# A change to a kernel

A Trainium2 kernel in raw Bass. Each change is traced through the code before it is run; then its result is given, and at the end why.

## The inputs

From the reference program:

~~~python
kernel_name = 'mk_adj_preln_d2_adj_r2_5b7474'
_drawn_inputs = setup_inputs
def setup_inputs(seed: int=0):
    np.random.seed(seed)
    _w = jnp.asarray
    def _rec_inputs():
        import jax
        import jax.numpy as jnp
        _gk = jax.random.key(seed)
        x = -0.000929 + 1 * jax.random.normal(jax.random.fold_in(_gk, 1), (4096, 128), jnp.float32)
        _w = (1.0 + jnp.arange(4096, dtype=jnp.float32)) ** (-0.5)
        _w = _w / _w.mean()
        _pij = jnp.clip(0.000976562 * _w[:, None] * _w[None, :], 0.0, 1.0)
        _a = jax.random.uniform(jax.random.fold_in(_gk, 2), (4096, 4096)) < _pij
        adj = _a.astype(jnp.int32)
        return (x, adj)
    x, adj = _rec_inputs()
    def _L0_gnn_setup():
        import jax, jax.numpy as jnp
        import numpy as np
        NEG_INF = -9000000000000000.0
        ALPHA = 0.2
        key = jax.random.key(seed)
        k1, k2, k3, k4 = jax.random.split(key, 4)
        N, F_IN, H, D = (4096, 128, 4, 32)
        h = jax.random.normal(k1, (N, F_IN), dtype=jnp.float32)
        adj = jax.random.randint(k2, (N, N), 0, 2, dtype=jnp.int32)
        W = jax.random.normal(k3, (F_IN, H * D), dtype=jnp.float32) * (1.0 / np.sqrt(F_IN))
        a = jax.random.normal(k4, (1, H, 2 * D), dtype=jnp.float32)
        return {'h': h, 'adj': adj, 'W': W, 'a': a}
    _L0_gnn_all = _L0_gnn_setup()
    _L0_gnn_in = {k: v for k, v in _L0_gnn_all.items() if k in ('W', 'a')}
    del _L0_gnn_all
    def _L1_gnn_setup():
        import jax, jax.numpy as jnp
        import numpy as np
        from jax import lax
        N = 4096
        D = 128
        CHUNK = 128
        key = jax.random.key(seed)
        k1, k2 = jax.random.split(key)
        x = jax.random.normal(k1, (N, D), dtype=jnp.float32)
        adj = jax.random.randint(k2, (N, N), 0, 2, dtype=jnp.int32)
        return {'x': x, 'adj': adj}
    _L1_gnn_all = _L1_gnn_setup()
    _L1_gnn_in = {k: v for k, v in _L1_gnn_all.items() if k in ()}
    del _L1_gnn_all
    return {'x': x, 'adj': adj, 'L0_gnn_W': _L0_gnn_in['W'], 'L0_gnn_a': _L0_gnn_in['a']}
def setup_inputs(seed=0):
    import zlib
    import numpy as np
    out = dict(_drawn_inputs(seed))
    spreads = {}
    factors = {}
    for name, (base, spread) in spreads.items():
        noise = np.random.default_rng([zlib.crc32(name.encode()), seed]).standard_normal(out[name].shape)
        drawn = base * np.exp(spread * noise) if base else spread * noise
        out[name] = jnp.asarray(drawn.astype(out[name].dtype))
    for name, factor in factors.items():
        out[name] = (out[name] * factor).astype(out[name].dtype)
    return out
~~~

## The kernel

This version passes the check below. Parts that the changes do not touch are left out, as marked.

~~~python
import itertools
from contextlib import ExitStack
import concourse.bass as bass
from concourse import mybir
F32 = mybir.dt.float32
I32 = mybir.dt.int32
I16 = mybir.dt.int16
BF16 = mybir.dt.bfloat16
F16 = mybir.dt.float16
ALU = mybir.AluOpType
ACT = mybir.ActivationFunctionType
AX = mybir.AxisListType.X
P = 128
# ... lines 14 to 23 left out
def general_path(nc, x, adj, W, a, out):
    N, D = x.shape
    H = a.shape[1]
    HD = a.shape[2] // 2
    T = N // P
# ... lines 29 to 33 left out
    with ExitStack() as top:
        def sb(name, shape, dt=F32):
            return top.enter_context(nc.sbuf_tensor(name, shape, dt))
        ps = top.enter_context(nc.psum_tensor("ps", [P, 8, 512], F32))
# ... lines 38 to 42 left out
        xs = sb("xs", [P, T, D])
# ... lines 44 to 56 left out
        hp = sb("hp", [P, D])
        pooled = sb("pooled", [P, 8])
        def layernorm(tag, load_x):
            with ExitStack() as ctx:
# ... lines 61 to 69 left out
                def _(sp):
                    if load_x:
                        sp.dma_start(wx[:, 0:D], W).then_inc(w_in, 16)
                        sp.dma_start(abc[:, :], a.rearrange("o h k -> o (h k)").broadcast_to([P, 2 * D])).then_inc(w_in, 16)
                        sp.dma_start(xs[:, :, :], x_v).then_inc(x_in, 16)
# ... lines 75 to 162 left out
        def dense_attention():
            with ExitStack() as ctx:
# ... lines 165 to 178 left out
                def _(dve):
                    nc.vector.memset(hp[:, :], 0.0).then_inc(tile_done, 1)
                    dve.wait_ge(tile_done, 1)
                    with dve.Fori(0, T) as t:
# ... lines 183 to 186 left out
                        for h in range(H):
# ... lines 188 to 196 left out
                            ch.step(nc.vector.tensor_scalar(hp[:, h * HD:(h + 1) * HD], ps[:, 4, 0:HD], rinv[:, h:h + 1], None, ALU.mult))
                        xt = xs[:, bass.ds(t, 1), :].rearrange("p o d -> p (o d)")
                        nc.vector.tensor_scalar(u[:, 0:D], hp[:, :], 0.0, None, ALU.min).then_inc(elu_in, 1)
                        dve.wait_ge(elu_out, t + 1)
                        ch.step(nc.vector.scalar_tensor_tensor(out=u[:, 0:D], in0=hp[:, :], scalar=0.0, in1=u[:, D:2 * D], op0=ALU.max, op1=ALU.add))
                        ch.step(nc.vector.tensor_scalar(u[:, 0:D], u[:, 0:D], -1.0, None, ALU.add))
                        ch.step(nc.vector.tensor_scalar(hp[:, :], xt, 1.0, None, ALU.mult))
                        ch.step(nc.vector.tensor_tensor(hp[:, :], hp[:, :], u[:, 0:D], ALU.add))
                        nc.vector.tensor_scalar(xt, hp[:, :], 1.0, None, ALU.mult).then_inc(tile_done, 1)
                        dve.wait_ge(tile_done, t + 2)
                @block.scalar
                def _(act):
                    with act.Fori(0, T) as t:
                        for h in range(H):
                            act.wait_ge(e_ready, t * H + h + 1)
                            nc.scalar.activation(u[:, :], u[:, :], ACT.Exp, bias=nmax[:, h:h + 1],
# ... lines 213 to 218 left out
                        nc.scalar.activation(u[:, D:2 * D], u[:, 0:D], ACT.Exp).then_inc(elu_out, 1)
# ... lines 220 to 243 left out
        def dense_max():
            with ExitStack() as ctx:
# ... lines 246 to 253 left out
                def _(sp):
                    with sp.Fori(0, N // NB) as i:
                        for b in range(NB):
                            sp.wait_ge(copied, i * NB + NB)
                            sp.dma_start(tb[:, b, :].bitcast(I32), adj[bass.ds(i * NB + b, 1), :].broadcast_to([P, N])).then_inc(mask_in[b], 16)
# ... lines 259 to 262 left out
                def _(dve):
                    nc.vector.memset(pooled[:, 0:NB], 0.0).then_inc(copied, NB)
                    dve.wait_ge(copied, NB)
                    with dve.Fori(0, N // NB) as i:
                        for b in range(NB):
                            dve.wait_ge(mask_in[b], i * 16 + 16)
                            nc.vector.memset(pooled[:, NB:NB + 1], 0.0)
                            nc.vector.tensor_tensor_reduce(out=u[:, :], in0=hT[:, :], in1=tb[:, b, :].bitcast(I32), scale=1.0, scalar=0.0,
# ... lines 271 to 274 left out
                    for t in range(T):
                        dve.wait_ge(tr_done, t + 1)
                        nc.vector.tensor_tensor(hn[:, t, :], ps[:, t % 4, 0:D], xs[:, t, :], ALU.add).then_inc(summed, 1)
# ... lines 278 to 289 left out
def tile_rows(table, t0, t1):
    pieces = []
    for a, b, strided in ROW_GROUPS:
        lo, hi = max(a, t0), min(b, t1)
        if lo < hi:
            rows = table[a * P:b * P, :].rearrange("(p g) d -> p g d" if strided else "(g p) d -> p g d", p=P)
            pieces.append((slice(lo, hi), rows[:, lo - a:hi - a, :]))
    return pieces
def edge_batches(tiles):
# ... lines 299 to 302 left out
    hubs = [(0, r, 8, 32, 4, 3) for r in range(8)]
    cuts = [1, 2, 4, 7, 10, 16, 22, 28, tiles]
    return [hubs[0:4], hubs[4:8]] + [[unit(t) for t in range(a, b)] for a, b in zip(cuts, cuts[1:])]
# ... lines 306 to 309 left out
BITS = 8
BIG = 1e30
WORD = 2.0 ** -25
class Plan:
    def __init__(self, tiles):
        self.batches = edge_batches(tiles)
        self.units = [u for b in self.batches for u in b]
        self.n, self.nb = len(self.units), len(self.batches)
        self.unit0, self.size, self.at, self.block0, self.free_after = [], [], [], [], []
# ... lines 319 to 321 left out
        for k, batch in enumerate(self.batches):
            size = sum(u[5] for u in batch)
            self.unit0.append(un)
            un += len(batch)
            self.size.append(size)
            self.block0.append(n)
            offs = [sum(u[5] for u in batch[:j]) for j in range(len(batch))]
# ... lines 329 to 343 stand in the diff
            for u in batch:
                self.word_at.append(at)
                at += 8 * u[4]
            self.word_room = max(self.word_room, at)
        self.blocks = n
        self.last = [max(i for i in range(self.n) if self.units[i][0] == t) for t in range(tiles)]
        self.batch_of_unit = [k for k, b in enumerate(self.batches) for _ in b]
    def steps(self, k):
        u = self.batches[min(k, self.nb - 1)][0]
        return u[3] // sublist(u) - 1
    def wide(self, k):
        return self.batches[min(k, self.nb - 1)][0][3] + 7 + self.steps(k)
    def third(self, k, heads):
        batch = self.batches[k]
        return heads if batch[0][2] == 1 and self.size[k] * (self.wide(k) + heads) + len(batch) <= 512 else 0
    def whole(self, k):
        return [] if k == 0 or not 0 <= k < self.nb else [0, 1] if k == 1 else [k]
    def tiles(self, k):
        return sorted({u[0] for j in self.whole(k) for u in self.batches[j]})
def edge_path(nc, x, adj, W, a, out, top, missed):
    N, D = x.shape
    H = a.shape[1]
    HD = a.shape[2] // 2
    T = N // P
    WX = D + 2 * H
    C = N // BITS
    plan = Plan(T)
    RING = plan.ring
    NV, NB, NBT = plan.n, plan.blocks, plan.nb
# ... lines 373 to 378 left out
    ps = top.enter_context(nc.psum_tensor("psf", [P, 8, 512], F32))
# ... lines 380 to 382 left out
    xs = sb("xsf", [P, T, D])
    idx = sb("idx", [P, NB], I32)
# ... lines 385 to 388 left out
    adjt = sb("adjf", [P, NA, N // 2], I32)
    flags = adjt[:, :, :].rearrange("p a n -> p (a n)").bitcast(BF16)[:, 0:NB * P]
    keep_table = nc.dram_tensor("keep_table", [NB, P], BF16).ap()
    def edge_attention():
      with ExitStack() as ctx:
        def sbl(name, shape, dt=F32):
            return ctx.enter_context(nc.sbuf_tensor(name, shape, dt))
        def sem(name):
            return ctx.enter_context(nc.semaphore(name))
        U = max(len(b) for b in plan.batches)
        XW = max(len(b) * (plan.wide(k) + plan.third(k, H)) for k, b in enumerate(plan.batches))
        SK = max(sum(u[5] for u in b) * b[0][3] for b in plan.batches)
        UK = max(len(b) * b[0][3] for b in plan.batches)
        SIZE = max(plan.size)
# ... lines 403 to 405 left out
        near = sbl("near", [P, SIZE * P], F16)
# ... lines 407 to 413 left out
        packw = sbl("packw", [P, BITS, P], F16)
# ... lines 415 to 418 left out
        maskk = sbl("maskk", [P, BITS], I32)
        qpos = sbl("qpos", [P, MAXB])
        rown = sbl("rown", [P, 1])
        X = sbl("X", [P, 2, XW])
        Xb = sbl("Xb", [P, 2, XW], BF16)
        s3 = sbl("s3", [P, 3, T, H], BF16)
# ... lines 425 to 431 stand in the diff
        part = sbl("part", [P, max(len(b) * b[0][4] for b in plan.batches)])
        place = sbl("place", [P, max(plan.size[k] * max(1, plan.steps(k)) for k in range(plan.nb))])
        slot_q = sbl("slot_q", [P, SIZE])
        eq = sbl("eq", [P, 2, SK], BF16)
        sq = sbl("sq", [P, RING, H])
        jq = sbl("jq", [P, 3, SIZE])
        e = sbl("e", [P, 24, H])
        SCANNED = max(plan.size[2:])
        HALO = 32
        LINE = P + 2 * HALO
        assert max(b[0][3] for b in plan.batches[2:]) <= HALO and SCANNED * H <= P
# ... lines 443 to 445 left out
        upto = sbl("upto", [SCANNED * H, LINE])
        mline = sbl("mline", [SCANNED * H, LINE])
# ... lines 448 to 454 stand in the diff
        mrem = sbl("mrem", [P, U, H])
        m3 = sbl("m3", [P, 2, U, 3, H], BF16)
# ... lines 457 to 460 left out
        ag = sbl("ag", [P, 2, U, D + H])
        den = sbl("den", [P, U, H])
# ... lines 463 to 469 stand in the diff
        agg = sbl("agg", [P, T, 2])
        veps = sbl("veps", [P, T])
# ... lines 472 to 499 left out
        hp_ready, ex_ready, var1_ready, rstd1_ready = sem("hp_ready"), sem("ex_ready"), sem("var1_ready"), sem("rstd1_ready")
        h1_ready, h1_stored = sem("h1_ready"), sem("h1_stored")
# ... lines 502 to 504 left out
        for k in range(NBT):
            oq_n.append(oq_n[-1] + -(-plan.size[k] // 8) + (k >= 2))
        gat_need, tot = [], [0, 0]
        for k in range(NBT):
            tot[k % 2] += 16 * plan.size[k]
            gat_need.append(tot[k % 2])
        NWH = sum(len(tile_rows(wh_table, t, t + 4)) for t in range(0, T, 4))
        POINTS = 4
        FLAGS = [(0, plan.block0[NBT - 2]), (plan.block0[NBT - 2], NB)]
        POOL_LN = T // 8 - 1
        NCONST = 1 + BITS + 8 + 1
        TAKE = [1, 4, 4, 3, 3, 4, 4, 4]
        TAKE += [T - 1 - sum(TAKE)]
        def taken(k, j):
            if k < 0:
                return plan.last[0] + 1
            part = (TAKE[k] * (j + 1) // POINTS if k else TAKE[0] if j >= 0 else 0) if k < len(TAKE) else 0
            tiles = sum(TAKE[:k]) + part
# ... lines 523 to 528 stand in the diff
        @block.sync
        def _(sp):
            sp.dma_start(wx[:, 0:D], W).then_inc(w_in, 16)
# ... lines 532 to 538 left out
            for c in range(4):
                for ts, rows in tile_rows(x, c * T // 4, (c + 1) * T // 4):
                    sp.dma_start(xs[:, ts, :], rows).then_inc(x_in[c], 16)
# ... lines 542 to 546 left out
            line = keep_table.rearrange("(o n) e -> o (n e)", o=1)
            loads = 0
            for f, (lo, hi) in enumerate(FLAGS):
# ... lines 550 to 552 left out
                for c in range(lo, hi, 30):
                    d = min(c + 30, hi)
                    sp.dma_start(flags[:, c * P:d * P], line[:, c * P:d * P].broadcast_to([P, (d - c) * P])).then_inc(flags_in, 16)
# ... lines 556 to 558 left out
        def _(pool):
# ... lines 560 to 564 left out
            for k in range(BITS):
# ... lines 566 to 587 left out
            for c in range(4):
                g = slice(c * T // 4, (c + 1) * T // 4)
                pool.wait_ge(var0_ready, c + 1)
                for t in range(c * T // 4, c * T // 4 + POOL_LN):
                    last = nc.gpsimd.tensor_scalar(hn[:, t, :], xs[:, t, :], agg[:, t, 0:1], 0.0, ALU.subtract, ALU.max)
                last.then_inc(c0_pool, 1)
                nc.gpsimd.tensor_tensor(rstd[:, g], veps[:, g], half[:, g], ALU.pow).then_inc(rstd0_ready, 1)
            for g in range(1, T // 4):
                pool.wait_ge(whx_ready, 4 * g + 4)
                nc.gpsimd.tensor_tensor(whsum, whx[:, 0:4, 0:D] if g == 1 else whsum, whx[:, 4 * g:4 * g + 4, 0:D], ALU.add
                                        ).then_inc(summed, 1)
# ... lines 599 to 607 stand in the diff
                if k < NBT:
                    pool.wait_ge(idx_ready, k + 1)
                    if plan.free_after[k] >= 0:
# ... lines 611 to 617 stand in the diff
                        if b == 12 and 2 < k < NBT - 1:
                            pool.wait_ge(sel_done, k + 2)
                        if b == 12 and k == NBT - 1:
# ... lines 621 to 625 left out
        def _(act):
# ... lines 627 to 657 left out
                    summed_to += 1
                    sum_words(summed_to)
            def diagonals(k):
# ... lines 661 to 669 stand in the diff
                    at, B = plan.off[k][u] * P, plan.batches[k][u][5]
                    act.wait_ge(mid_ready, k + 1)
                    if k:
                        act.wait_ge(r_ready, plan.unit0[k])
                    nc.scalar.activation(near[:, at:at + B * P], iota2[:, 0:B * P], ACT.Abs, bias=mid[:, u:u + 1],
                                         scale=per_n[:, u:u + 1]).then_inc(near_ready, 1)
            def one_hots(k):
                for j in range(0, plan.size[k], 8):
                    nb = min(8, plan.size[k] - j)
# ... lines 679 to 681 left out
                    nc.scalar.copy(OQ[:, plan.at[k] + j:plan.at[k] + j + nb, :],
                                   ps[:, 5 - 2 * ((oq_n[k] + j // 8) % 2), :].bitcast(BF16)[:, 0:nb * P].rearrange("p (b q) -> p b q", q=P)
                                   ).then_inc(oq_ready, 1)
            def stops_out(k):
                if k >= 2:
                    n, R = oq_n[k + 1] - 1, plan.size[k] * H
# ... lines 688 to 693 left out
            def exponentials(k):
                for j in plan.whole(k):
                    act.wait_ge(d_ready, j + 1)
                    bl = slice(plan.at[j], plan.at[j] + plan.size[j])
                    nc.scalar.activation(G[:, bl, D:D + H], dq[:, bl, :], ACT.Exp).then_inc(p_ready, 1)
            def elus(k):
# ... lines 700 to 706 stand in the diff
                    if k - 2 >= 1:
                        act.wait_ge(hp_ready, k - 2)
                    nc.scalar.copy(ag[:, k % 2, j, :], ps[:, 6 + t % 2, 0:D + H]).then_inc(ag_ready, 1)
            def h1_out(f):
                tl = plan.tiles(f)
                if tl:
                    act.wait_ge(rstd1_ready, f)
# ... lines 714 to 720 stand in the diff
                        if f == NBT - 1:
                            if j < len(tl) // 2:
                                act.wait_ge(above_mean, j + 1)
                                nc.scalar.activation(rows_h[:, j, :], rows_h[:, j, :], ACT.Copy, scale=rstd[:, t:t + 1]).then_inc(last_h1_ready, 1)
                        else:
                            nc.scalar.activation(rows_h[:, j, :], xs[:, t, :], ACT.Relu, bias=bias[:, t:t + 1],
                                                 scale=rstd[:, t:t + 1]).then_inc(h1_ready, 1)
                    if f == NBT - 1:
                        act.wait_ge(last_h1_ready, len(tl))
                    else:
                        act.wait_ge(h1_ready, tl[-1] + 1)
                    (_, rows), = tile_rows(h1_table, tl[0], tl[-1] + 1)
                    act.dma_start(rows, rows_h).then_inc(h1_stored, 16)
            sum_words_to(words_done(-1, POINTS - 1))
            for k in range(NBT + 1):
                if k in (NBT - 1, NBT):
                    f = k - NBT + 1
                    act.wait_ge(keep_turned, f + 1)
                    nb = FLAGS[f][1] - FLAGS[f][0]
# ... lines 740 to 746 stand in the diff
                    exponentials(k - 2)
                if k < NBT:
                    one_hots(k)
                sum_words_to(words_done(k, 1))
                if k == 1:
                    act.wait_ge(wh_stored, 16 * NWH)
                    act.wait_ge(mean_done, 1)
                    nc.scalar.copy(mwh[:, 0:D], ps[:, 7, 0:D]).then_inc(mean_ready, 1)
# ... lines 755 to 765 stand in the diff
            sums_out(NBT - 1, slice(0, 2))
            elus(NBT - 2)
            sums_out(NBT - 1, slice(2, None))
            h1_out(NBT - 3)
            elus(NBT - 1)
            h1_out(NBT - 2)
            h1_out(NBT - 1)
            act.wait_ge(h1_stored, 16 * (NBT - 1))
        @block.tensor
        def _(pe):
            def pack(t):
# ... lines 777 to 779 left out
                for k in range(BITS):
# ... lines 781 to 793 left out
            for g in range(T // 4 + 1):
# ... lines 795 to 812 left out
                if g == 2:
                    pe.wait_ge(consts, NCONST)
                    pe.wait_ge(packw_ready, BITS + 1)
# ... lines 816 to 819 left out
            def pack_to(last):
                nonlocal packs
                while packs < last:
                    packs += 1
                    pack(packs)
            def offsets(k):
                nu, K = len(plan.batches[k]), plan.batches[k][0][3]
                pe.wait_ge(x_ready, k + 1)
                if k:
                    pe.wait_ge(sel_read, k)
                Xk = X[:, k % 2, 0:nu * plan.wide(k)].rearrange("p (u w) -> p u w", u=nu)
                nc.tensor.matmul(ps[:, 2, 512 - nu:512], tri[:, :], Xk[:, :, K + 1], start=True, stop=True).then_inc(off_done, 1)
            def max_back(k):
                if 2 <= k < NBT:
                    R = plan.size[k] * H
                    pe.wait_ge(mline_ready, k - 1)
                    nc.tensor.transpose(ps[:, 4, 3 * P:3 * P + R], mline[0:R, HALO:HALO + P], ident[0:R, 0:R]).then_inc(mline_done, 1)
                elif plan.whole(k):
                    pe.wait_ge(max_ready, k)
                    nblk = 0
                    for j in plan.whole(k):
                        for u, unit in enumerate(plan.batches[j]):
# ... lines 842 to 847 left out
            def select(k):
                W_, two = plan.wide(k), plan.third(k, H)
                WT = W_ + two
                pe.wait_ge(xb_ready, k + 1)
                for u, unit in enumerate(plan.batches[k]):
# ... lines 853 to 867 left out
            def turn(k):
                for j in range(0, plan.size[k], 8):
# ... lines 870 to 872 left out
                    for b in range(j, min(j + 8, plan.size[k])):
# ... lines 874 to 881 left out
            def end_lines(k):
                if k >= 2:
                    n, S = oq_n[k + 1] - 1, plan.size[k]
# ... lines 885 to 890 left out
            def score_lines(k):
                S = plan.size[k]
                pe.wait_ge(lr_ready, k - 1)
                to_lines(ps[0:S * H, 4, 0:3 * P], ee[:, k % 2, :, :], S, ident).then_inc(lines_done, 1)
            def scores_by_row(j):
                if j >= 2:
                    return score_lines(j)
                Kj = plan.batches[j][0][3]
                pe.wait_ge(e2_ready, j + 1)
                pe.wait_ge(oq_ready, oq_n[j + 1])
                for u, unit in enumerate(plan.batches[j]):
                    for b in range(unit[5]):
                        o = plan.off[j][u] + b
                        last = nc.tensor.matmul(ps[:, 4, u * Kj * H:(u + 1) * Kj * H], OQ[:, plan.at[j] + o, :],
                                                E2[:, o * Kj * H:(o + 1) * Kj * H], start=(b == 0), stop=(b == unit[5] - 1))
                last.then_inc(rowe_done, 1)
            def aggregate(k, part=slice(None)):
                tl = plan.tiles(k)
                if tl:
                    pe.wait_ge(oq_ready, oq_n[k] + -(-plan.size[k] // 8))
                for t in tl[part]:
                    pe.wait_ge(g_ready, t + 1)
                    if t >= 2:
                        pe.wait_ge(ag_ready, t - 1)
                    blocks = [plan.at[j] + plan.off[j][u] + b for j in plan.whole(k)
                              for u, unit in enumerate(plan.batches[j]) if unit[0] == t for b in range(unit[5])]
                    for n, b in enumerate(blocks):
                        nc.tensor.matmul(ps[:, 6 + t % 2, 0:D + H], OQ[:, b, :], G[:, b, 0:D + H], start=(n == 0), stop=False)
                    if t == 0:
# ... lines 920 to 926 stand in the diff
                pe.wait_ge(keep_ready, f + 1)
                pe.wait_ge(words_summed, T - 1)
                nc.tensor.transpose(ps[0:hi - lo, 0, :].bitcast(BF16)[:, f * P:(f + 1) * P], keep[:, lo:hi], identb[:, :]).then_inc(keep_turned, 1)
# ... lines 930 to 943 stand in the diff
                    means()
                pack_to(words_free(k, 0))
                pack_to(words_free(k, 1))
                if k == NBT:
                    aggregate(k - 2, slice(0, 3))
                    scores_by_row(k - 1)
                    aggregate(k - 2, slice(3, 5))
# ... lines 951 to 962 stand in the diff
            step = ch.step
            V = nc.vector
# ... lines 965 to 970 left out
            def apart(ins):
                n = mark(ins)
                yield
                need(n)
            def together(*stages):
                stages = list(stages)
                while stages:
                    stages = [st for st in stages if next(st, True) is None]
# ... lines 979 to 981 left out
            for k in range(BITS):
# ... lines 983 to 994 left out
            for c in range(4):
                dve.wait_ge(x_in[c], 16 * len(tile_rows(x, c * T // 4, (c + 1) * T // 4)))
                ts = range(c * T // 4, (c + 1) * T // 4)
                for t in ts:
                    n = mark(V.bn_stats(stats[:, t % 8, :], xs[:, t, :]))
# ... lines 1000 to 1005 left out
                for t in ts[POOL_LN:]:
                    last = V.tensor_scalar(hn[:, t, :], xs[:, t, :], agg[:, t, 0:1], 0.0, ALU.subtract, ALU.max)
# ... lines 1008 to 1022 left out
            def extract(k):
# ... lines 1024 to 1047 left out
                yield from apart(V.tensor_scalar(wi[:, 0:nu * K].rearrange("p (u k) -> p u k", u=nu), src, 1.0 / WORD, None, ALU.mult))
                cnd = cand[:, 0:nu * K * BITS]
                yield from apart(V.tensor_tensor(cnd.rearrange("p (k b) -> p k b", b=BITS), spread(wi[:, 0:nu * K], nu * K, BITS),
                                     maskk[:, :].rearrange("p (o k) -> p o k", o=1).broadcast_to([P, nu * K, BITS]), ALU.bitwise_and))
# ... lines 1052 to 1056 left out
                for q in range(0, M, 8):
                    for u, m in lists:
                        n = mark(V.max(Xk[:, u, m + q:m + q + 8], cnd[:, (u * K + m) * BITS:(u * K + m + M) * BITS]))
                    if q + 8 < M:
                        for i, (u, m) in enumerate(lists):
                            yield
                            need(n - len(lists) + 1 + i)
                            c = slice((u * K + m) * BITS, (u * K + m + M) * BITS)
# ... lines 1065 to 1070 left out
                yield from apart(V.tensor_scalar(vk, Xk[:, :, 0:K], float(C), None, ALU.is_ge))
                mark(V.tensor_copy(Xk[:, :, K + 2], rown[:, :].broadcast_to([P, nu])))
                if steps:
                    cg = part[:, 0:nu * (steps + 1)].rearrange("p (u g) -> p u g", u=nu)
                    yield from apart(V.tensor_reduce(cg, vk.rearrange("p u (g m) -> p u g m", m=M), AX, ALU.add))
# ... lines 1076 to 1079 left out
            def rows_of_edges(k):
                batch = plan.batches[k]
                nu, K = len(batch), batch[0][3]
                wide, two = plan.wide(k), plan.third(k, H)
# ... lines 1084 to 1109 left out
                if plan.free_after[k] >= 0:
                    dve.wait_ge(agg_done, plan.tiles(plan.free_after[k])[-1] + 1)
                yield
                need(n)
                yield from apart(V.tensor_copy(Xh[0][:, :, 0:own], Xk[:, :, 0:own]))
                V.tensor_tensor(Xh[1][:, :, 0:own], Xk[:, :, 0:own], Xh[0][:, :, 0:own], ALU.subtract).then_inc(xb_ready, 1)
                for us in ([range(nu)] if nu < 3 else [range(0, nu // 2), range(nu // 2, nu)]):
# ... lines 1117 to 1120 left out
                    V.tensor_scalar(Rm[:, plan.at[k] + B0:plan.at[k] + B1, :].rearrange("p b q -> p (b q)"), near[:, B0 * P:B1 * P], 1.0, None,
                                    ALU.is_lt).then_inc(r_ready, len(us))
            def edges(k):
# ... lines 1124 to 1129 left out
                two = plan.third(k, H)
# ... lines 1131 to 1150 left out
                pr = prod[:, 0:S * K].rearrange("p (b k) -> p b k", b=S)
                slot = kq[:, bl]
                if steps:
                    yield from apart(V.tensor_tensor(place[:, 0:S], sel[:, :, K + 3], kq[:, bl], ALU.add))
                    yield from apart(V.scalar_tensor_tensor(out=place[:, 0:S], in0=place[:, 0:S], scalar=float(sublist(batch[0])), in1=place[:, 0:S],
                                                            op0=ALU.is_ge, op1=ALU.mult))
                    slot = slot_q[:, 0:S]
                    yield from apart(V.tensor_tensor(slot, kq[:, bl], place[:, 0:S], ALU.max))
                yield from apart(V.tensor_tensor(eqk, slots[:, 0:K].rearrange("p (o k) -> p o k", o=1).broadcast_to([P, S, K]),
# ... lines 1160 to 1163 left out
                yield from apart(V.tensor_reduce(jq[:, 0, 0:S], pr, AX, ALU.add))
                n = mark(V.tensor_scalar(high[:, bl].bitcast(I32), jq[:, 0, 0:S].bitcast(I32), 255 << 23, None, ALU.bitwise_and))
                m = mark(V.tensor_scalar(jq[:, 1, 0:S].bitcast(I32), jq[:, 0, 0:S].bitcast(I32), 23, 9,
# ... lines 1167 to 1169 left out
                yield from apart(V.scalar_tensor_tensor(out=jq[:, 2, 0:S], in0=jq[:, 0, 0:S], scalar=-float((127 + 9) * C),
                                                        in1=high[:, bl], op0=ALU.add, op1=ALU.subtract))
                need(m)
                V.scalar_tensor_tensor(out=idx[:, bl], in0=jq[:, 1, 0:S].bitcast(I32), scalar=float((127 + 9) * C),
                                       in1=jq[:, 2, 0:S], op0=ALU.max, op1=ALU.add).then_inc(idx_ready, 1)
            def line_ends(k):
                S = plan.size[k]
# ... lines 1177 to 1180 left out
            def scores(k):
                K, S = plan.batches[k][0][3], plan.size[k]
                at = slice(plan.at[k], plan.at[k] + S)
                dve.wait_ge(gathered[k % 2], gat_need[k])
                if k >= 2:
                    ek = ee[:, k % 2, 1:1 + S, :]
                    yield from apart(V.tensor_tensor(ek, sq[:, at, :], G[:, at, D:D + H], ALU.add))
                    V.scalar_tensor_tensor(out=ek, in0=ek, scalar=ALPHA, in1=ek, op0=ALU.mult, op1=ALU.max).then_inc(lr_ready, 1)
                    return
                yield from apart(V.tensor_tensor(e[:, at, :], sq[:, at, :], G[:, at, D:D + H], ALU.add))
                yield from apart(V.scalar_tensor_tensor(out=e[:, at, :], in0=e[:, at, :], scalar=ALPHA, in1=e[:, at, :], op0=ALU.mult, op1=ALU.max))
                eqk = eq[:, k % 2, 0:S * K].rearrange("p (b k o) -> p b k o", b=S, o=1).broadcast_to([P, S, K, H])
                ek = e[:, at, :].rearrange("p b (o h) -> p b o h", o=1).broadcast_to([P, S, K, H])
                V.tensor_tensor(E2[:, 0:S * K * H].rearrange("p (b k h) -> p b k h", b=S, k=K), eqk, ek, ALU.mult
                                ).then_inc(e2_ready, 1)
            def maxima(k):
                tl = plan.tiles(k)
# ... lines 1198 to 1201 left out
                if k >= 2:
                    R = plan.size[k] * H
                    dve.wait_ge(oq_ready, oq_n[k + 1])
                    dve.wait_ge(lines_done, k - 1)
                    yield from apart(V.tensor_tensor_scan(upto[0:R, :], stops[0:R, k % 2, 0:LINE], ps[0:R, 4, P - HALO:2 * P + HALO], -BIG, ALU.add, ALU.max))
# ... lines 1207 to 1213 left out
                yield from apart(V.tensor_scalar(vk, vk, -1.0, BIG, ALU.add, ALU.mult))
                dve.wait_ge(rowe_done, k + 1)
                emk = em[:, 0:nu * K, :]
                yield from apart(V.tensor_tensor(emk, ps[:, 4, 0:nu * K * H].rearrange("p (k h) -> p k h", h=H), spread(vk, nu * K, H), ALU.add))
                o = mv[:, 4 * k:4 * k + nu, :] if k < 2 else mrow[:, 0:nu, :]
                yield from apart(V.tensor_reduce(o, emk.rearrange("p (u k) h -> p u h k", u=nu), AX, ALU.max))
                if k == 0:
                    return
                if k == 1:
                    nu = 1
                    yield from apart(V.tensor_reduce(mrow[:, 0, :], mv[:, :, :].rearrange("p v h -> p h v"), AX, ALU.max))
                mr, mm, m_ = mrow[:, 0:nu, :], mrem[:, 0:nu, :], m3[:, (k + 1) % 2, 0:nu, :, :]
                yield from apart(V.tensor_copy(m_[:, :, 0, :], mr))
                yield from apart(V.tensor_tensor(mm, mr, m_[:, :, 0, :], ALU.subtract))
                yield from apart(V.tensor_copy(m_[:, :, 1, :], mm))
                V.tensor_tensor(m_[:, :, 2, :], mm, m_[:, :, 1, :], ALU.subtract).then_inc(max_ready, 1)
            def less_max(k):
                if k >= 2:
                    S = plan.size[k]
# ... lines 1233 to 1239 left out
                for j in plan.whole(k):
                    S = plan.size[j]
                    at = slice(plan.at[j], plan.at[j] + S)
                    mb_ = ps[:, 4, n0 * 12:(n0 + S) * 12].rearrange("p (b a h) -> p b h a", b=S, a=3)
                    yield from apart(V.tensor_reduce(dq[:, at, :], mb_, AX, ALU.add))
                    yield from apart(V.tensor_tensor(dq[:, at, :], e[:, at, :], dq[:, at, :], ALU.subtract))
                    V.tensor_scalar(dq[:, at, :], dq[:, at, :], 0.0, None, ALU.min).then_inc(d_ready, 1)
                    n0 += S
            def distances_to_max(k):
                yield from maxima(k)
                if plan.whole(k):
                    yield
                    yield from less_max(k)
            def weigh(k):
                for j in plan.whole(k):
                    dve.wait_ge(p_ready, j + 1)
                    for u, unit in enumerate(plan.batches[j]):
# ... lines 1257 to 1259 left out
                        last = V.tensor_tensor(g, g, G[:, bl, D:D + H].rearrange("p b (h o) -> p b h o", o=1).broadcast_to(
# ... lines 1261 to 1264 left out
            def finish(k, lo=0, hi=None):
                tl = plan.tiles(k)
                hi = hi or len(tl)
                nt = hi - lo
                g = slice(tl[lo], tl[hi - 1] + 1)
                sums_k, hp_k = ag[:, k % 2, lo:hi, :], hp[:, lo:hi, :]
                dve.wait_ge(ag_ready, tl[hi - 1] + 1)
                yield from apart(V.reciprocal(den[:, lo:hi, :], sums_k[:, :, D:D + H]))
                scaled = V.tensor_tensor(hp_k.rearrange("p t (h d) -> p t h d", h=H),
                                         sums_k[:, :, 0:D].rearrange("p t (h d) -> p t h d", h=H),
                                         den[:, lo:hi, :].rearrange("p t (h o) -> p t h o", o=1).broadcast_to([P, nt, H, HD]),
                                         ALU.mult)
                if hi == len(tl):
                    scaled.then_inc(hp_ready, 1)
                    dve.wait_ge(hp_ready, k)
                else:
                    yield from apart(scaled)
                yield from apart(V.scalar_tensor_tensor(out=xs[:, g, :].rearrange("p t d -> p (t d)"), in0=hp_k.rearrange("p t d -> p (t d)"), scalar=0.0,
                                                        in1=xs[:, g, :].rearrange("p t d -> p (t d)"), op0=ALU.max, op1=ALU.add))
            def finish_rest(k):
                tl = plan.tiles(k)
                nt = len(tl)
# ... lines 1287 to 1293 stand in the diff
                yield
                need(n)
                for t in tl:
                    n = mark(V.bn_aggr(agg[:, t, :], stats[:, t % 8, :]))
                yield
                need(n)
                V.tensor_scalar(veps[:, g], agg[:, g, 1], EPS, None, ALU.add).then_inc(var1_ready, 1)
                V.tensor_scalar(bias[:, g], agg[:, g, 0], -1.0, None, ALU.mult).then_inc(var1_ready, 1)
            def split_scores():
                dve.wait_ge(whx_ready, T)
                s_all = whx[:, :, D + H:D + 2 * H]
                E3 = E2[:, 0:T * H].rearrange("p (t h) -> p t h", h=H)
# ... lines 1306 to 1310 left out
            def split_mean():
                dve.wait_ge(mean_ready, 2)
                step(V.tensor_copy(mwh3[:, 0, :], mwh[:, :]))
                step(V.tensor_tensor(mwh[:, :], mwh[:, :], mwh3[:, 0, :], ALU.subtract))
                step(V.tensor_copy(mwh3[:, 1, :], mwh[:, :]))
                V.tensor_tensor(mwh3[:, 2, :], mwh[:, :], mwh3[:, 1, :], ALU.subtract).then_inc(mean_split, 1)
            def when(there, stage, k):
                return [stage(k)] if there else []
# ... lines 1319 to 1325 stand in the diff
                        together(finish(k - 3, 0, 3))
                    together(*when(k - 2 < NBT, less_max, k - 2))
                    together(*when(k - 2 < NBT, weigh, k - 2))
# ... lines 1329 to 1340 stand in the diff
                together(*when(k - 2 > 1, weigh, k - 2))
                together(*when(new, edges, k))
                if 2 <= k < NBT:
                    line_ends(k)
                together(*when(0 <= k - 2 < 2, maxima, k - 2))
                if k in (NBT - 3, NBT - 1):
                    lo, hi = FLAGS[0 if k == NBT - 3 else 1]
# ... lines 1348 to 1356 stand in the diff
                V.tensor_scalar(last_h1[:, j, :], xs[:, t, :], agg[:, t, 0:1], 0.0, ALU.subtract, ALU.max).then_inc(above_mean, 1)
            dve.wait_ge(above_mean, len(tl))
            dve.wait_ge(rstd1_ready, NBT - 1)
            for j, t in enumerate(tl[len(tl) // 2:], len(tl) // 2):
# ... lines 1361 to 1374 left out
    def edge_max():
      with ExitStack() as ctx:
        def sbl(name, shape, dt=F32):
            return ctx.enter_context(nc.sbuf_tensor(name, shape, dt))
# ... lines 1379 to 1385 left out
        SIZES += [1] * (NB - sum(SIZES))
        GROUPS = [(sum(SIZES[:g]), w) for g, w in enumerate(SIZES)]
        assert sum(SIZES) == NB and max(SIZES) == Q and NEAR <= NG
        GROUP_OF = [g for g, w in enumerate(SIZES) for _ in range(w)]
# ... lines 1390 to 1408 left out
        def _(pool):
            for g, (n0, w) in enumerate(GROUPS):
# ... lines 1411 to 1416 left out
        def _(act):
            for g, (n0, w) in enumerate(GROUPS):
                act.wait_ge(back_done, g + 1)
                if g >= 3:
                    act.wait_ge(pool_done, ends_to(sum(GROUPS[g - 3]) - 1))
                nc.scalar.copy(Sb[:, g % 3, 0:w * P], ps[:, BACK[g % 3], 0:w * P]).then_inc(sb_ready, 1)
        @block.tensor
        def _(pe):
            pe.wait_ge(ones_ready, 1)
            nc.tensor.matmul(ps[:, 6, 0:3], onesf[:, :], missed[:, 0:3], start=True, stop=True).then_inc(miss_done, 1)
            for step in range(len(GROUPS) + 2):
                if step < len(GROUPS):
                    g, (n0, w) = step, GROUPS[step]
                    pe.wait_ge(found[g % NG], 16 * sum(SIZES[g % NG:g + 1:NG]))
# ... lines 1431 to 1457 left out
        def _(dve):
# ... lines 1459 to 1466 left out
            ch.step(V.tensor_copy(missed[:, 3:4].bitcast(I32), missed[:, 2:3]))
            def row_maxima(m):
# ... lines 1469 to 1472 left out
                if F > 1:
                    if r == 0:
                        last = V.tensor_copy(pl[:, 0, :], o)
                    else:
                        last = V.tensor_tensor(pl[:, 0, :], pl[:, 0, :], o, ALU.max)
                    last.then_inc(pool_used, 1)
                    dve.wait_ge(pool_used, i + 1)
                    if r == F - 1:
                        V.scalar_tensor_tensor(out=rows_out[:, t, :], in0=pl[:, 0, :], scalar=-1.0, in1=xs[:, t, :],
                                               op0=ALU.add, op1=ALU.add).then_inc(out_ready, 1)
                else:
                    V.scalar_tensor_tensor(out=rows_out[:, t, :], in0=o, scalar=-1.0, in1=xs[:, t, :],
                                           op0=ALU.add, op1=ALU.add).then_inc(pool_used, 1)
            for step in range(len(GROUPS) + 2):
                if step < len(GROUPS):
# ... lines 1488 to 1496 left out
                    if g >= 3:
                        dve.wait_ge(pool_done, ends_to(sum(GROUPS[g - 3]) - 1))
# ... lines 1499 to 1518 left out
def gnn_kernel(nc, x, adj, W, a, out):
    with ExitStack() as kept:
        missed = kept.enter_context(nc.sbuf_tensor("missed", [P, 4], F32))
        with ExitStack() as top:
            edge_path(nc, x, adj, W, a, out, top, missed)
        gap = nc.values_load(missed[0:1, 3:4].bitcast(I32), min_val=0, max_val=1 << 24)
# ... lines 1525 to 1528 left out
def kernel(**inputs):
# ... lines 1530 to 1535 left out
    for name in _INS:
        a = _np.ascontiguousarray(inputs[name])
        arrays[f"in_{name}_dram"] = a
        args.append(nc.dram_tensor(f"in_{name}_dram", a.shape, _mybir.dt.from_np(a.dtype), kind="ExternalInput").ap())
    for i, (shape, dtype) in enumerate(_OUTS):
        dt = _mybir.dt.from_np(_np.dtype(dtype))
        args.append(nc.dram_tensor(f"out_{i}_dram", shape, dt, kind="ExternalOutput").ap())
# ... lines 1543 to 1546 left out
~~~

## The check

Each version is built for the chip and then run in the instruction-level simulator with its race detector on. The run must end, and the outputs must be finite and agree with the reference within bounds. A version can fail by a data race, a semaphore race, a deadlock, NaN or inf, wrong values, a read of memory that it has not written, or a refusal by the build. The simulator fills memory that was never written with NaN and refuses most reads of bytes that still belong to an earlier tile.

## Change 1, to the kernel above

~~~diff
--- before.py
+++ after.py
@@ -329,15 +329,12 @@
             self.off.append(offs)
             self.unit_block0 += [n + o for o in offs]
             n += size
-        users = [[0, 1]] + [[k] for k in range(2, self.nb)]
-        room = [max(sum(self.size[k] for k in u) for u in users[s::3]) for s in range(3)]
-        for i, user in enumerate(users):
-            at = sum(room[:i % 3])
-            for k in user:
-                self.at.append(at)
-                at += self.size[k]
-                self.free_after.append(users[i - 3][-1] if i >= 3 else -1)
-        self.ring = sum(room)
+        hubs, gap = self.size[0] + self.size[1], self.size[2] + self.size[3]
+        third = hubs + gap + self.size[4] - self.size[7]
+        self.at = [0, self.size[0], hubs, hubs + self.size[2], hubs + gap, 0, max(self.size[5:]), third, 0, max(self.size[5:])]
+        self.free_after = [-1, -1, -1, -1, -1, 1, 3, 4, 5, 6]
+        self.ring = hubs + gap + self.size[4]
+        assert self.nb == 10 and self.at[6] + self.size[6] <= third and self.at[8] + self.size[8] <= self.at[6]
         self.word_at, self.word_room = [], 0
         for k, batch in enumerate(self.batches):
             at = 0 if k == self.nb - 1 else self.word_room
@@ -425,7 +422,8 @@
         s3b = sbl("s3b", [P, U, H], BF16)
         wd = sbl("wd", [P, plan.word_room])
         wi = sbl("wi", [P, UK], I32)
-        cand = sbl("cand", [P, UK * BITS], I32)
+        assert SIZE * P >= 2 * UK * BITS
+        cand = near[:, :].bitcast(I32)[:, 0:UK * BITS]
         valid = sbl("valid", [P, 3, UK])
         mid = sbl("mid", [P, U])
         per_n = sbl("per_n", [P, U])
@@ -448,7 +446,7 @@
         dq = sbl("dq", [P, RING, H])
         E2 = sbl("E2", [P, SK * H])
         em = sbl("em", [P, UK, H])
-        prod = E2[:, 0:SK]
+        prod = em[:, :, :].rearrange("p k h -> p (k h)")[:, 0:SK]
         wsel = sbl("wsel", [P, max(len(b) * b[0][3] for b in plan.batches if 8 * b[0][4] > b[0][3])])
         mv = sbl("mv", [P, 8, H])
         mrow = sbl("mrow", [P, U, H])
@@ -463,7 +461,7 @@
         hp = sbl("hp_f", [P, U, D])
         ex = sbl("ex", [P, U, D])
         dnone = sbl("dnone", [P, U, P], BF16)
-        h1b = sbl("h1b", [P, U, D])
+        h1b = ex
         mwh = sbl("mwh", [P, D + H])
         mwh3 = sbl("mwh3", [P, 3, D + H], BF16)
         stats = sbl("stats", [P, 8, 6])
@@ -523,6 +521,8 @@
             return plan.last[min(tiles, T - 1)] + 1
         def words_done(k, j):
             return max([t for t in range(T) if plan.last[t] < taken(k, j)], default=-1)
+        def ex_at(k):
+            return U - 1 if k == 1 else 0
         def words_free(k, j):
             return min(words_done(k, j) + 2, T - 1)
         assert all(taken(k, POINTS - 1) >= plan.unit0[k + 1] + len(plan.batches[k + 1]) for k in range(NBT - 1))
@@ -599,9 +599,9 @@
                 pool.wait_ge(summed, g)
             pool.wait_ge(wh_stored, 16 * NWH)
             for k in range(NBT + 3):
-                tl = plan.tiles(k - 3)
-                if tl:
-                    pool.wait_ge(var1_ready, 2 * (k - 3))
+                for j in (1, 2) if k == 5 else (k - 3,) if k > 5 else ():
+                    tl = plan.tiles(j)
+                    pool.wait_ge(var1_ready, 2 * j)
                     g = slice(tl[0], tl[-1] + 1)
                     ch.step(nc.gpsimd.tensor_tensor(rstd[:, g], veps[:, g], half[:, g], ALU.pow))
                     nc.gpsimd.tensor_tensor(bias[:, g], bias[:, g], rstd[:, g], ALU.mult).then_inc(rstd1_ready, 1)
@@ -611,7 +611,7 @@
                         pool.wait_ge(agg_done, plan.tiles(plan.free_after[k])[-1] + 1)
                     for b in range(plan.size[k]):
                         n = plan.block0[k] + b
-                        if b == (7, 8, 9)[min(k, 2)] and 1 <= k <= 2 or b == 7 and 2 < k < NBT - 1:
+                        if b == 8 and k == 1 or b == 9 and k == 2 or b == 7 and 2 < k < NBT - 1:
                             pool.wait_ge(off_done, k + 2)
                         if b == 7 and k == NBT - 1:
                             pool.wait_ge(lines_done, k - 2)
@@ -661,9 +661,9 @@
                 tl = plan.tiles(k)
                 if tl:
                     act.wait_ge(none_ready, k)
-                    if k > 1:
+                    if k > 2:
                         act.wait_ge(agg_done, tl[0])
-                for j, t in enumerate(tl):
+                for j, t in enumerate(tl, k == 2):
                     nc.scalar.activation(dnone[:, j, :], identb[:, :], ACT.Copy, scale=none[:, t:t + 1]).then_inc(dnone_ready, 1)
             def distances(k):
                 for u in range(len(plan.batches[k])):
@@ -700,7 +700,9 @@
                 tl = plan.tiles(k)
                 if tl:
                     act.wait_ge(hp_ready, k)
-                    nc.scalar.activation(ex[:, 0:len(tl), :], hp[:, 0:len(tl), :], ACT.Exp).then_inc(ex_ready, 1)
+                    if k > 2:
+                        act.wait_ge(h1_stored, 16 * (k - 1))
+                    nc.scalar.activation(ex[:, ex_at(k):ex_at(k) + len(tl), :], hp[:, 0:len(tl), :], ACT.Exp).then_inc(ex_ready, 1)
             def sums_out(k, part=slice(None)):
                 for j, t in list(enumerate(plan.tiles(k)))[part]:
                     act.wait_ge(agg_done, t + 1)
@@ -714,7 +716,7 @@
                     if f == NBT - 1:
                         rows_h = E2[:, 0:len(tl) * D].rearrange("p (t d) -> p t d", d=D)
                     else:
-                        rows_h = h1b[:, 0:len(tl), :]
+                        rows_h = h1b[:, ex_at(f):ex_at(f) + len(tl), :]
                         if f >= 2:
                             act.wait_ge(h1_stored, 16 * (f - 1))
                     for j, t in enumerate(tl):
@@ -740,7 +742,8 @@
                     nc.scalar.copy(keepT[0:nb, f, :], ps[0:nb, 0, :].bitcast(BF16)[:, f * P:(f + 1) * P]).then_inc(keep_copied, 1)
                 if k < NBT:
                     distances(k)
-                elus(k - 3)
+                if k > 4:
+                    elus(k - 3)
                 diagonals(k - 2)
                 sum_words_to(words_done(k, 0))
                 if k > 3:
@@ -755,11 +758,18 @@
                 sum_words_to(words_done(k, 2))
                 if k == 3:
                     exponentials(1)
-                sums_out(k - 2)
+                if k == 4:
+                    sums_out(1)
+                if k > 3:
+                    sums_out(k - 2)
                 if k < NBT:
                     stops_out(k)
                 sum_words_to(words_done(k, 3))
-                if k < NBT:
+                if k == 4:
+                    elus(1)
+                if k == 5:
+                    h1_out(1)
+                if 4 < k < NBT:
                     h1_out(k - 3)
             exponentials(NBT - 1)
             diagonals(NBT - 1)
@@ -920,7 +930,7 @@
                         pe.wait_ge(mean_split, 1)
                     pe.wait_ge(dnone_ready, t + 1)
                     for h in range(3):
-                        last = nc.tensor.matmul(ps[:, 6 + t % 2, 0:D + H], dnone[:, t - tl[0], :], mwh3[:, h, :], start=False, stop=(h == 2))
+                        last = nc.tensor.matmul(ps[:, 6 + t % 2, 0:D + H], dnone[:, t - tl[0] + (k == 2), :], mwh3[:, h, :], start=False, stop=(h == 2))
                     last.then_inc(agg_done, 1)
             def turn_flags(f):
                 lo, hi = FLAGS[f]
@@ -930,14 +940,16 @@
             for k in range(NBT + 2):
                 if k in (NBT - 1, NBT):
                     turn_flags(k - NBT + 1)
-                if k < NBT:
-                    offsets(k)
+                if k == 0:
+                    offsets(0)
                 pack_to(words_free(k - 1, 3))
-                if k <= NBT and k != 3:
+                if 2 <= k - 2 <= NBT - 2:
                     max_back(k - 2)
                 if k < NBT:
                     select(k)
                     turn(k)
+                if 0 <= k - 2 < 2:
+                    scores_by_row(k - 2)
                 if k == 3:
                     max_back(1)
                 if k == 0:
@@ -951,12 +963,17 @@
                     max_back(k - 1)
                     aggregate(k - 2, slice(5, None))
                 else:
-                    aggregate(k - 2)
+                    if k == 4:
+                        aggregate(1)
+                    if k - 2 > 1:
+                        aggregate(k - 2)
                     if k < NBT:
                         end_lines(k)
-                    if 0 <= k - 1 < NBT:
+                    pack_to(words_free(k, 2))
+                    if k + 1 < NBT:
+                        offsets(k + 1)
+                    if 2 <= k - 1 < NBT:
                         scores_by_row(k - 1)
-                pack_to(words_free(k, 2))
         @block.vector
         def _(dve):
             ch = Chain(dve, chain)
@@ -1287,7 +1304,7 @@
                 g = slice(tl[0], tl[-1] + 1)
                 dve.wait_ge(ex_ready, k)
                 line = lambda ap: ap.rearrange("p t d -> p (t d)")
-                yield from apart(V.scalar_tensor_tensor(out=line(xs[:, g, :]), in0=line(ex[:, 0:nt, :]), scalar=1.0,
+                yield from apart(V.scalar_tensor_tensor(out=line(xs[:, g, :]), in0=line(ex[:, ex_at(k):ex_at(k) + nt, :]), scalar=1.0,
                                                         in1=line(xs[:, g, :]), op0=ALU.min, op1=ALU.add))
                 for t in tl:
                     n = mark(V.bn_stats(stats[:, t % 8, :], xs[:, t, :]))
@@ -1319,7 +1336,8 @@
             take_words(-1, POINTS - 1)
             for k in range(NBT + 3):
                 new = k < NBT
-                together(*when(new, extract, k))
+                if k == 0:
+                    together(extract(0))
                 if k > NBT:
                     together(*when(k - 2 < NBT, maxima, k - 2))
                     if k == NBT + 1:
@@ -1329,12 +1347,15 @@
                     together(finish(k - 3, 3 if k == NBT + 1 else 0))
                     together(finish_rest(k - 3))
                     continue
-                together(*when(plan.tiles(k - 3), finish, k - 3))
+                if k == 5:
+                    together(finish_rest(1))
+                together(*when(k > 4 and plan.tiles(k - 3), finish, k - 3))
                 if k == 0:
                     split_scores()
                 together(*when(new, rows_of_edges, k), *when(2 <= k - 2 < NBT, distances_to_max, k - 2))
+                together(*when(0 <= k - 2 < 2, scores, k - 2))
                 take_words(k, 0)
-                together(*when(plan.tiles(k - 3), finish_rest, k - 3))
+                together(*when(k > 4 and plan.tiles(k - 3), finish_rest, k - 3))
                 take_words(k, 1)
                 if k == 2:
                     split_mean()
@@ -1348,9 +1369,11 @@
                     V.tensor_scalar(keep[:, lo:hi], kq[:, lo:hi], 0.0, None, ALU.is_gt).then_inc(keep_ready, 1)
                 take_words(k, 2)
                 together(*when(k - 2 == 1, less_max, k - 2))
-                together(*when(0 <= k - 1 < NBT, scores, k - 1))
-                together(*when(k - 2 == 1, weigh, k - 2))
                 take_words(k, 3)
+                together(*when(k + 1 < NBT, extract, k + 1), *when(k - 2 == 1, weigh, k - 2))
+                if k == 4:
+                    together(finish(1))
+                together(*when(2 <= k - 1 < NBT, scores, k - 1))
             tl = plan.tiles(NBT - 1)
             last_h1 = E2[:, 0:len(tl) * D].rearrange("p (t d) -> p t d", d=D)
             for j, t in enumerate(tl):
~~~

### Trace

**Step 1. The hunks, in order.**
1. Plan ring: fixed `self.at`, `free_after`, `ring`, with an assertion.
2. `cand` becomes an int32 view of `near`, with an assertion.
3. `prod` moves from `E2` to `em`.
4. `h1b = ex`, one buffer for the ELU exponentials and the h1 rows.
5. `ex_at(k)`: U-1 for k == 1, otherwise 0.
6. Pool: waits on `var1_ready` for batches 1 and 2 both at k == 5.
7. Pool: the `off_done` wait for k == 1 moves from block 7 to block 8.
8. `diagonals`: no `agg_done` wait at k == 2, which uses `dnone` slot 1.
9. `elus`: new wait `h1_stored >= 16*(k-1)` for k > 2, offset in `ex`.
10. `h1_out`: rows come from `ex_at(f)`.
11. ACT loop: `elus` only for k > 4; `sums_out(1)` and `elus(1)` at k == 4, `h1_out(1)` at k == 5.
12. PE: `dnone` slot; `offsets(k+1)` at the end of trip k; `scores_by_row` moved; `aggregate(1)` at k == 4.
13. DVE: `finish_rest` offset, `extract(k+1)` at the end of trip k, scores of hubs two trips late, `finish(1)` at k == 4, `finish_rest(1)` at k == 5.

**Step 2. Batches.** T = 32. There are two hub batches of 4 units, each 3 blocks, so `size[0] = size[1] = 12`. `cuts` gives eight more batches: tile 1; 2-3; 4-6; 7-9; 10-15; 16-21; 22-27; 28-31. NBT = 10, which the `nb == 10` term requires, and U = 6. `tiles(1) = [0]`, `tiles(2) = [1]`, `tiles(3) = [2, 3]`.

**Step 3. Ring.** Batch 5 starts at 0 after batch 1 is aggregated; batch 6 after 3; 7 after 4; 8 after 5; 9 after 6. PE runs `aggregate(k-2)` in trip k, so `rows_of_edges(6)`, waiting for tile 3, is served by PE trip 5. The same holds through 9. Later block counts come from left-out lines, so extents rest on the assertions and cannot be formed here. No ordering fault shows.

**Step 4. Can `offsets(k+1)` at the end of PE trip k starve?** It waits `x_ready >= k+2`, made by `extract(k+1)` at the end of DVE trip k. Before that, DVE does `take_words(k, 3)`, needing words up to `words_done(k, 3)`. PE has run `pack_to(words_free(k, 2))`, that is `words_done(k, 2) + 2`. `TAKE` moves at most one tile between points, except the last entry, 31 - 26 = 5, whose parts are 1, 2, 3, 5: a move of 2, still covered. `sel_read >= k+1` belongs to batch k, whose `edges(k)` precedes `extract(k+1)`. No cycle.

**Step 5. Hub scores delayed.** `scores(0)` runs in DVE trip 2 before `edges(2)`, so `eq[:, 0]` still holds batch 0. The wait `gathered[0] >= gat_need[0]` cannot be filled by batch 2, because Pool needs `idx_ready >= 3`, raised in the later `edges(2)`. `maxima(0)` waits `rowe_done >= 1` before `scores(1)` overwrites `E2` in trip 3. `max_back(1)` waits `max_ready >= 1`, so bank 4 has been read. `score_lines(2)` waits `lr_ready >= 1`, after `less_max(1)`. These close.

**Step 6. Aliases.** `em` is read in `maxima(0)` and `maxima(1)`, after `edges(k)` in its trip; `prod` is written by the same engine in the next `edges`. Chained stages keep them apart. `cand` in `extract(k+1)` overwrites `near` after `rows_of_edges(k)`; ACT writes `near` again only after `mid_ready >= k+2`. The line raising `mid_ready` is left out; the printed `r_ready` wait protects the previous reads. Nothing printed contradicts this.

**Step 7. Batches 1 and 2 in the tail of attention.** PE trip 4 runs `aggregate(1)`, then `aggregate(2)`. `dnone` slot 0 serves tile 0 and slot 1 tile 1: `enumerate(tl, k == 2)` matches `(k == 2)` in the matmul. ACT trip 4 runs `sums_out(1)`, `sums_out(2)`, and `elus(1)` waits `hp_ready >= 1` from `finish(1)`, late in DVE trip 4. In trip 5 `finish_rest(1)` waits `ex_ready >= 1` before `finish(2)` overwrites `hp`. Pool at k == 5 waits `var1_ready` 2 and 4, both raised by DVE trip 5 without batch 5 gathers. It runs on.

**Step 8. Who supplies the new `h1_stored` waits?** The added lines are `if k > 2:` and `act.wait_ge(h1_stored, 16 * (k - 1))` inside `elus`. Each `h1_out(f)` issues one DMA on ACT: `act.dma_start(rows, rows_h).then_inc(h1_stored, 16)`. The final wait `16 * (NBT - 1)` = 144 matches nine stores, f = 1..9.
- ACT trip 5: `elus(2)` has no wait; `h1_out(1)`, `h1_out(2)` bring 32.
- Trip 6: `elus(3)` waits 32, met; `h1_out(3)` brings 48.
- Trip 9: `elus(6)` waits 80, met by f = 1..5; `h1_out(6)` brings 96.
- Trip 10: `elus(7)` waits 96, met. The condition `4 < k < NBT` is false at k = 10, so `h1_out(7)` does not run here.

**Step 9. After the loop.** The order is `exponentials(9)`, `diagonals(9)`, `sums_out(9, slice(0, 2))`, `elus(NBT - 2)`, `sums_out(9, slice(2, None))`, `h1_out(NBT - 3)`. `elus(8)` waits `h1_stored >= 16 * 7` = 112. Only f = 1..6 have been issued, 96. The seventh store is `h1_out(7)`, two calls later on the same ACT program. Could a left-out line add 16 elsewhere? The closing count of 144 is exactly ACT's nine stores, so an extra increment would break that wait's meaning. ACT therefore waits for its own later DMA.

**Step 10. Does everything follow it into the stall?** `finish_rest(8)` waits `ex_ready >= 8`, raised only by the `ex` activation behind that wait. DVE stops there, so `h1_stored` cannot reach 112. `elus(9)` has the same defect: it asks 128 before `h1_out(8)`. From `h1_out(2)` on, main-loop order puts each store before the next ELU; the tail has it reversed.

**Step 11. Weighing.** Ring extents and the assertions remain unproved, since block counts are left out, but no printed line shows them failing. The missing seventh store holds on every schedule: 96 available, 112 demanded, supplier behind the wait. The forecast is a hang in the attention phase's tail.

Verdict before the run: it deadlocks (chance of passing: 4 in 100).

### Result

The version deadlocked.

~~~text
DeadlockException: Deadlock detected!
simulate(): machine quiescent with 22 timeline(s) still parked — deadlock:
  core 0 I-1328: parked on SemWait { wait: SyncWait { sync_type: semaphore, id: 173, ant_name: Some("h1_stored"), wait_mode: sem_ge_imm, wait_value: Some(112), wait_reg: None }, receive_overhead_ns: 8 }
  core 0 I-4421: parked on SemWait { wait: SyncWait { sync_type: semaphore, id: 169, ant_name: Some("ex_ready"), wait_mode: sem_ge_imm, wait_value: Some(8), wait_reg: None }, receive_overhead_ns: 7 }
[cut]
~~~

## Trying a fix

Steps 8 to 10 found this: `h1_stored` parked at 112 is `elus(8)` ahead of `h1_out(7)`, and `ex_ready` parked at 8 is `finish_rest(8)`. The rest is cut. In the tail each store must precede the next ELU; `elus(9)` needs 128 from `h1_out(8)`.

~~~diff
--- before.py
+++ after.py
@@ -775,9 +775,9 @@
             diagonals(NBT - 1)
             sums_out(NBT - 1, slice(0, 2))
+            h1_out(NBT - 3)
             elus(NBT - 2)
             sums_out(NBT - 1, slice(2, None))
-            h1_out(NBT - 3)
+            h1_out(NBT - 2)
             elus(NBT - 1)
-            h1_out(NBT - 2)
             h1_out(NBT - 1)
             act.wait_ge(h1_stored, 16 * (NBT - 1))
~~~

`h1_out(7)` needs 96 stored and `rstd1_ready` 7, which follows `finish_rest(7)` and `elus(7)`. It brings 112 for `elus(8)`; `h1_out(8)` then brings 128 for `elus(9)`. No moved store needs a later ELU, and all waits protecting the shared buffer remain. PE still gets `ag_ready` 30 before tile 31. The main risk is a race or wrong value that the hang hid in the untested tail or in `edge_max`. Chance of passing: 85 in 100.

The patched version passed the check.

The run confirms that the reordered tail ends, with no race and right values in the simulator; the patched version was not run on a chip. The patch cures the fault and keeps the shared buffer. It gives up no overlap that change 1 allowed between the ELUs of batches 8 and 9 and the preceding store: the added wait in `elus` already asks for that store to have ended. By the code, a separate `h1b` with the `h1_stored` wait taken out of `elus` would also remove the cause of the hang, but it gives up the merge, and with this ring its 3,072 bytes a partition would no longer fit in SBUF; a separate buffer alone would leave the wait as well. This was not run. The moves of `h1_out(7)` and of `h1_out(8)` were not tested apart.

## Why change 1 failed

The deciding rule comes from the code: one program's wait stands before its only remaining supplier. The first kernel had the same tail order, but `h1b` was its own buffer and `elus` had no `h1_stored` wait. A chip would stop too, since the missing 16 comes only after the wait.

The trace in hindsight. The forecast was right, by the real cause. Steps 8 and 9 decided it, and step 10 named the `ex_ready` wait that the message shows. Step 10's "DVE stops there, so `h1_stored` cannot reach 112" gives the wrong reason: ACT's own parked wait holds back the seventh store, and the stop at `ex_ready` follows from that.

False: step 1, item 7, "moves from block 7 to block 8": `(7, 8, 9)[min(k, 2)]` already gave 8 for k = 1 and 9 for k = 2, so that edit is inert. False: step 4, "31 - 26 = 5, whose parts are 1, 2, 3, 5: a move of 2": the eight entries sum to 27, so the last is 4, with parts 1, 2, 3, 4.

Steps 3 and 6 rested partly on left-out lines. That a program was built and ran settles that the ring and `cand` assertions hold. The second reversed wait, 128 in `elus(9)`, stays in the patched version, where `h1_out(8)` now comes before it.

To carry over. When a wait is added to guard the reuse of a buffer, count the increments that can arrive without anything behind that wait. Where the wait's own engine issues the stores, only those placed before it count, in the tail after the loop as well as in the loop.
